# ScalarE scratch ordering between the threshold-count and squared-sum passes of an attention plus quantised FFN kernel

A Trainium2 kernel in raw Bass, reviewed for correctness before it was run.

## The reference

~~~python
import numpy as np
import jax
import jax.numpy as jnp
def _softmax(x, axis=-1):
    return jax.nn.softmax(x, axis=axis)
def _gelu(x):
    return jax.nn.gelu(x, approximate=True)
def _silu(x):
    return jax.nn.silu(x)
def _sigmoid(x):
    return jax.nn.sigmoid(x)
def _layernorm(x, axis=-1, eps=1e-05):
    m = jnp.mean(x, axis=axis, keepdims=True)
    v = jnp.var(x, axis=axis, keepdims=True)
    return (x - m) / jnp.sqrt(v + eps)
def _scatter_add(tgt, idx, src, axis=0):
    return tgt.at[idx].add(src)
def _segment_sum(src, seg, n):
    return jax.ops.segment_sum(src, seg, n)
kernel_name = 'mk_xattn_ffn_d1_seqx_r4_c53b2c'
def setup_inputs(seed: int=0):
    np.random.seed(seed)
    _w = jnp.asarray
    def _rec_inputs():
        import jax
        import jax.numpy as jnp
        _rk = jax.random.key(seed)
        x = 0.5 + 0.2887 * jax.random.normal(jax.random.fold_in(_rk, 1), (4, 512, 512), jnp.float32)
        _lenS = 512 - jax.random.randint(jax.random.fold_in(_rk, 7), (4,), 0, max(1, 512 // 4) + 1, jnp.int32)
        _lenS2 = 512 - jax.random.randint(jax.random.fold_in(_rk, 8), (4,), 0, max(1, 512 // 4) + 1, jnp.int32)
        _ctx_512P = jax.random.normal(jax.random.fold_in(_rk, 11), (4, 16, 128), jnp.float32)
        _ctx_512c = jax.random.dirichlet(jax.random.fold_in(_rk, 511), 0.3 * jnp.ones((16,), jnp.float32), (4, 512))
        _ctx_512t = jnp.einsum('bsk,bkd->bsd', _ctx_512c, _ctx_512P)
        _ctx_512t = _ctx_512t * jax.lax.rsqrt(jnp.mean(jnp.square(_ctx_512t)) + 1e-12) * 0.953939
        ctx_512 = -0.000392918 + 0.999932 * (_ctx_512t + 0.3 * jax.random.normal(jax.random.fold_in(_rk, 611), (4, 512, 128), jnp.float32))
        return (x, ctx_512)
    x, ctx_512 = _rec_inputs()
    def _L0_xattn_setup():
        import jax, jax.numpy as jnp
        import numpy as np
        B, N, D = (16, 512, 128)
        H = 4
        TOP_K_RATIO = 0.3
        key = jax.random.key(seed)
        k1, k2, k3, k4 = jax.random.split(key, 4)
        h = jax.random.normal(k1, (B, N, D), dtype=jnp.float32)
        adj_raw = jax.random.uniform(k2, (B, N, N), dtype=jnp.float32)
        lim = 1.0 / np.sqrt(D)
        Wq = jax.random.uniform(k3, (D, D), minval=-lim, maxval=lim, dtype=jnp.float32)
        Wk = jax.random.uniform(k4, (D, D), minval=-lim, maxval=lim, dtype=jnp.float32)
        gamma_raw = jnp.float32(-0.85)
        return {'h': h, 'adj_raw': adj_raw, 'Wq': Wq, 'Wk': Wk, 'gamma_raw': gamma_raw}
    _L0_xattn_all = _L0_xattn_setup()
    _L0_xattn_in = {k: v for k, v in _L0_xattn_all.items() if k in ('Wq', 'Wk', 'gamma_raw')}
    del _L0_xattn_all
    def _L0_ffn_setup():
        import jax, jax.numpy as jnp
        import numpy as np
        EPS = 1e-05
        RMS_EPS = 1e-06
        def _rmsnorm(x):
            return x * jax.lax.rsqrt(jnp.mean(x * x, axis=-1, keepdims=True) + RMS_EPS)
        def _act_quant(x):
            scale = 127.0 / jnp.clip(jnp.max(jnp.abs(x), axis=-1, keepdims=True), EPS)
            q = jnp.round(jnp.clip(x * scale, -128.0, 127.0)) / scale
            return x + jax.lax.stop_gradient(q - x)
        def _weight_quant(w):
            scale = 1.0 / jnp.clip(jnp.mean(jnp.abs(w)), EPS)
            q = jnp.round(jnp.clip(w * scale, -1.0, 1.0)) / scale
            return w + jax.lax.stop_gradient(q - w)
        def _bitlinear(x, w):
            xq = _act_quant(_rmsnorm(x))
            wq = _weight_quant(w)
            return jnp.einsum('bsi,oi->bso', xq, wq)
        key = jax.random.key(seed)
        k1, k2, k3, k4 = jax.random.split(key, 4)
        B, S, D, F = (2, 512, 512, 2048)
        x = jax.random.normal(k1, (B, S, D), dtype=jnp.float32)
        w_gate = jax.random.normal(k2, (F, D), dtype=jnp.float32) * 0.02
        w_up = jax.random.normal(k3, (F, D), dtype=jnp.float32) * 0.02
        w_down = jax.random.normal(k4, (D, F), dtype=jnp.float32) * 0.02
        return {'x': x, 'w_gate': w_gate, 'w_up': w_up, 'w_down': w_down}
    _L0_ffn_all = _L0_ffn_setup()
    _L0_ffn_in = {k: v for k, v in _L0_ffn_all.items() if k in ('w_gate', 'w_up', 'w_down')}
    del _L0_ffn_all
    return {'x': x, 'ctx_512': ctx_512, 'L0_xattn_Wq': _L0_xattn_in['Wq'], 'L0_xattn_Wk': _L0_xattn_in['Wk'], 'L0_xattn_gamma_raw': _L0_xattn_in['gamma_raw'], 'L0_ffn_w_gate': _L0_ffn_in['w_gate'], 'L0_ffn_w_up': _L0_ffn_in['w_up'], 'L0_ffn_w_down': _L0_ffn_in['w_down']}
def reference(x, ctx_512, L0_xattn_Wq, L0_xattn_Wk, L0_xattn_gamma_raw, L0_ffn_w_gate, L0_ffn_w_up, L0_ffn_w_down):
    import jax
    import jax.numpy as jnp
    def _L0_xattn_ref(h, adj_raw, Wq, Wk, gamma_raw):
        import jax, jax.numpy as jnp
        import numpy as np
        B, N, D = (16, 512, 128)
        H = 4
        TOP_K_RATIO = 0.3
        b, n, dm = h.shape
        d = dm // H
        Q = (h @ Wq.T).reshape(b, n, H, d).transpose(0, 2, 1, 3)
        K = (h @ Wk.T).reshape(b, n, H, d).transpose(0, 2, 1, 3)
        sim = jnp.einsum('bhnd,bhmd->bnm', Q, K) / (jnp.sqrt(jnp.float32(d)) * H)
        k = max(1, int(n * TOP_K_RATIO))
        topk_vals = jax.lax.top_k(sim, k)[0]
        threshold = topk_vals[:, :, -1:]
        sparse_mask = (sim >= threshold).astype(sim.dtype)
        A_learned = jax.nn.sigmoid(sim) * sparse_mask
        A_learned = (A_learned + jnp.swapaxes(A_learned, -1, -2)) * 0.5
        gamma = jax.nn.sigmoid(gamma_raw)
        return (1.0 - gamma) * adj_raw + gamma * A_learned
    def _L0_ffn_ref(x, w_gate, w_up, w_down):
        import jax, jax.numpy as jnp
        import numpy as np
        EPS = 1e-05
        RMS_EPS = 1e-06
        def _rmsnorm(x):
            return x * jax.lax.rsqrt(jnp.mean(x * x, axis=-1, keepdims=True) + RMS_EPS)
        def _act_quant(x):
            scale = 127.0 / jnp.clip(jnp.max(jnp.abs(x), axis=-1, keepdims=True), EPS)
            q = jnp.round(jnp.clip(x * scale, -128.0, 127.0)) / scale
            return x + jax.lax.stop_gradient(q - x)
        def _weight_quant(w):
            scale = 1.0 / jnp.clip(jnp.mean(jnp.abs(w)), EPS)
            q = jnp.round(jnp.clip(w * scale, -1.0, 1.0)) / scale
            return w + jax.lax.stop_gradient(q - w)
        def _bitlinear(x, w):
            xq = _act_quant(_rmsnorm(x))
            wq = _weight_quant(w)
            return jnp.einsum('bsi,oi->bso', xq, wq)
        gate = jax.nn.silu(_bitlinear(x, w_gate))
        up = _bitlinear(x, w_up)
        return _bitlinear(gate * up, w_down)
    x = x + _L0_xattn_ref(ctx_512, _layernorm(x, axis=-1), L0_xattn_Wq, L0_xattn_Wk, L0_xattn_gamma_raw)
    x = x + _L0_ffn_ref(_layernorm(x, axis=-1), L0_ffn_w_gate, L0_ffn_w_up, L0_ffn_w_down)
    return x
_drawn_inputs = setup_inputs
def setup_inputs(seed=0):
    import zlib
    import numpy as np
    out = dict(_drawn_inputs(seed))
    spreads = {}
    factors = {}
    for name, (base, spread) in spreads.items():
        noise = np.random.default_rng([zlib.crc32(name.encode()), seed]).standard_normal(out[name].shape)
        drawn = base * np.exp(spread * noise) if base else spread * noise
        out[name] = jnp.asarray(drawn.astype(out[name].dtype))
    for name, factor in factors.items():
        out[name] = (out[name] * factor).astype(out[name].dtype)
    return out
~~~

## The kernel before

This version failed with a data race:

~~~text
RaceCondition: Single-core race (core 0)
WRITE(junk_s) without proper synchronization with prior op WRITE(junk_s) which is Activation instruction #100, but this WRITE is only synchronized with Activation instructions through #99.
Prior Instruction I-1529 : ACT Activation wait:S[thr_act]>=9 out=[dt.int8@junk_s_set:[[2048, 128], [1, 512]], dt.float32@srch_set+12:[[32, 128], [1, 1]]] in=[dt.float32@sim_set:[[2048, 128], [1, 512]], dt.float32@srch_set+4:[[32, 128], [1, 1]], 1, 0] func=ActivationFunctionType.Sign  update:S[cnt_act]++1
Current Instruction I-1540 : ACT Activation wait:S[xc_ready]>=5 out=[dt.int8@junk_s_set:[[2048, 128], [1, 512]], dt.float32@xs_set+8:[[48, 128], [1, 1]]] in=[dt.float32@xc_set:[[2048, 128], [1, 512]], 0, 1, 0] func=ActivationFunctionType.Square  update:S[ssx_ready]++1
~~~

~~~python
from contextlib import ExitStack
import concourse.bass as bass
from concourse import mybir
P = 128
F32 = mybir.dt.float32
BF16 = mybir.dt.bfloat16
I32 = mybir.dt.int32
I8 = mybir.dt.int8
ALU = mybir.AluOpType
ACT = mybir.ActivationFunctionType
AX = mybir.AxisListType
RMAX = bass.bass_isa.ReduceOp.max
MAGIC = 12582912.0
BIG = 3.0e38
HEADS, TOP_K_RATIO = 4, 0.3
LN_EPS, RMS_EPS, Q_EPS = 1e-5, 1e-6, 1e-5
def build(nc, x, ctx_h, Wq, Wk, gamma_raw, w_gate, w_up, w_down, out):
    B, N, D = x.shape
    DM = ctx_h.shape[2]
    F = w_gate.shape[0]
    NT = N // P
    KD = D // P
    NU = F // 512
    KF = F // P
    TILES = B * NT
    GROUP = 2048
    K_TOP = max(1, int(N * TOP_K_RATIO))
    SIM_SCALE = 1.0 / (float(DM // HEADS) ** 0.5 * HEADS)
    AIM = K_TOP - 4.5
    START_Z = 0.525
    STEPS = (1 / 170, 1 / 250, 1 / 250, 1 / 500)
    LAST_STEP = 24
    LEAD = 9
    BISECTIONS = 300
    assert NT == 4 and DM == P and NU == 4 and N == D == 512
    with ExitStack() as stack:
        def sb(name, shape, dt=F32):
            return stack.enter_context(nc.sbuf_tensor(name, shape, dt))
        def ps(name, shape, dt=F32):
            return stack.enter_context(nc.psum_tensor(name, shape, dt))
        def sem(name):
            return stack.enter_context(nc.semaphore(name))
        X = sb("X", [P, B, NT, D])
        C = sb("C", [P, B, NT, DM])
        WgT = sb("WgT", [P, F // P, KD, P], BF16)
        WuT = sb("WuT", [P, F // P, KD, P], BF16)
        WdT = sb("WdT", [P, KF, D], BF16)
        identf = sb("identf", [P, P])
        onesf = sb("onesf", [P, P])
        wqk = sb("wqk", [P, 2, DM])
        M = sb("M", [P, DM])
        iota8 = sb("iota8", [P, 8])
        halfc = sb("halfc", [P, 8])
        gam = sb("gam", [P, 8])
        wsum = sb("wsum", [P, 3, 4])
        wm = sb("wm", [P, 3])
        ws = sb("ws", [P, 3])
        S0 = sb("S0", [P, 4 * GROUP])
        S1 = sb("S1", [P, 4 * GROUP])
        wq_b = sb("wq_b", [P, 2, GROUP], BF16)
        S0b = S0[:, :].bitcast(BF16)
        hq = S0b[:, 0:2 * F].rearrange("p (a f) -> p a f", a=2)
        hqT = S0b[:, 2 * F:4 * F].rearrange("p (a k m) -> p a k m", a=2, k=KF)
        junk_w = WdT[:, :, :].rearrange("p k d -> p (k d)").rearrange("p (g f) -> p g f", g=4)
        h = S1[:, 0:2 * F].rearrange("p (a f) -> p a f", a=2)
        yh = S1[:, 2 * F:3 * F]
        sg = S1[:, 3 * F:3 * F + 1024].rearrange("p (a f) -> p a f", a=2)
        junk_a = S1[:, 3 * F + 1024:4 * F].bitcast(I8).rearrange("p (a f) -> p a f", a=4)
        hT = sb("hT", [P, N])
        GT = sb("GT", [P, N])
        sim = sb("sim", [P, NT, N])
        xc = sb("xc", [P, NT, N])
        sig_a = sb("sig_a", [P, NT, N])
        sig_b = wq_b[:, :, :].rearrange("p a f -> p (a f)").bitcast(F32).rearrange("p (t n) -> p t n", t=NT)
        SIG = [sig_a, sig_a, sig_b, sig_a]
        mask = sb("mask", [P, N])
        below = sb("below", [P, N])
        junk_s = sb("junk_s", [P, NT, N], I8)
        qx = sb("qx", [P, NT, D], BF16)
        xqT = sb("xqT", [P, NT, KD, P], BF16)
        bnx = sb("bnx", [P, NT, 6])
        mvx = sb("mvx", [P, NT, 2])
        bns = sb("bns", [P, NT, 6])
        mvs = sb("mvs", [P, NT, 2])
        lnc = sb("lnc", [P, 4, NT])
        srch = sb("srch", [P, 8, NT])
        sd, nthr, thr_t, cs, c_fin, idx, thr, ptmp = (srch[:, k, :] for k in range(8))
        m8 = sb("m8", [P, NT, 8])
        pick = sb("pick", [P, NT, 8])
        miss = sb("miss", [P, 2])
        flag = sb("flag", [P, 2])
        brk = sb("brk", [P, 8])
        xs = sb("xs", [P, 12, NT])
        sumx, nmean, ssx, amx, var_x, rr, m_x, dx, inv_x, qsx, su_x = (xs[:, k, :] for k in range(11))
        gsc = sb("gsc", [P, 2, NT])
        usc = sb("usc", [P, 2, NT])
        su2 = sb("su2", [P, 2, NT])
        ssh = sb("ssh", [P, 4, 2])
        am4 = sb("am4", [P, 4, NU])
        amh = sb("amh", [P, 4])
        hsc = sb("hsc", [P, 8])
        qh = sb("qh", [P, 4])
        dh = sb("dh", [P, 4])
        G = [ps(f"G{k}", [P, 512]) for k in range(2)]
        U = [ps(f"U{k}", [P, 512]) for k in range(2)]
        DN = ps("DN", [P, 512])
        AT = ps("AT", [P, 512])
        SIM = ps("SIM", [P, 512])
        TR = ps("TR", [P, 512])
        TRB = [TR, AT]
        s_small = sem("s_small")
        s_ctx = sem("s_ctx")
        s_xin = [sem(f"s_xin{k}") for k in range(B)]
        s_win = [[sem(f"s_win{w}_{g}") for g in range(4)] for w in range(3)]
        s_const = sem("s_const")
        s_wabs = sem("s_wabs")
        s_wtot = sem("s_wtot")
        s_wscale = sem("s_wscale")
        s_wy_act = sem("s_wy_act")
        s_wy_pool = sem("s_wy_pool")
        dve_step = sem("dve_step")
        s_wq = sem("s_wq")
        s_wtg = [sem(f"s_wtg{k}") for k in range(2)]
        s_m = sem("s_m")
        s_msb = sem("s_msb")
        s_gam = sem("s_gam")
        s_gamc = sem("s_gamc")
        ctxT_psum = sem("ctxT_psum")
        hT_ready = sem("hT_ready")
        gt_psum = sem("gt_psum")
        GT_ready = sem("GT_ready")
        sim_psum = sem("sim_psum")
        sim_ready = sem("sim_ready")
        sig_ready = sem("sig_ready")
        xstat = sem("xstat")
        simstat = sem("simstat")
        thr_act = sem("thr_act")
        thr_dve = sem("thr_dve")
        cnt_act = sem("cnt_act")
        miss_ready = sem("miss_ready")
        flag_ready = sem("flag_ready")
        a_ready = sem("a_ready")
        w_ready = sem("w_ready")
        aT_psum = sem("aT_psum")
        x1_ready = sem("x1_ready")
        xc_ready = sem("xc_ready")
        ssx_ready = sem("ssx_ready")
        amx_ready = sem("amx_ready")
        rr_ready = sem("rr_ready")
        qsx_ready = sem("qsx_ready")
        xcoef = sem("xcoef")
        yx_ready = sem("yx_ready")
        qx_ready = sem("qx_ready")
        xqT_ready = [sem(f"xqT_ready{k}") for k in range(NT)]
        g_psum = sem("g_psum")
        u_psum = sem("u_psum")
        silu_done = sem("silu_done")
        mul_done = sem("mul_done")
        ssh_ready = sem("ssh_ready")
        amh_ready = sem("amh_ready")
        hcoef = sem("hcoef")
        yh_ready = sem("yh_ready")
        hq_ready = sem("hq_ready")
        hqT_ready = [sem(f"hqT_ready{k}") for k in range(2)]
        down_psum = sem("down_psum")
        final_done = sem("final_done")
        s_out = sem("s_out")
        W_ORDER = [(0, 2, 1, 3), (2, 3, 0, 1), (0, 1, 2, 3)]
        STAGE = [S0, S1, S0]
        block = stack.enter_context(nc.Block())
        def attention_slot(attn, slot):
            for a in range(1, B):
                k = slot + LEAD - NU * NT * (a - 1)
                if 0 <= k <= LAST_STEP:
                    attn(a, k)
        @block.sync
        def _(sp):
            sp.dma_start(C[:, :, :, :], ctx_h.rearrange("b (t p) d -> p b t d", p=P)).then_inc(s_ctx, 16)
            sp.dma_start(wqk[:, 0, :], Wq).then_inc(s_small, 16)
            sp.dma_start(wqk[:, 1, :], Wk).then_inc(s_small, 16)
            sp.dma_start(gam[:, 0:1], gamma_raw.to_broadcast([P, 1])).then_inc(s_small, 16)
            sp.dma_start(X[:, 0], x[0].rearrange("(t p) d -> p t d", p=P)).then_inc(s_xin[0], 16)
            for w, src in ((0, w_gate), (1, w_up)):
                for g in range(4):
                    sp.dma_start(STAGE[w][:, g * GROUP:(g + 1) * GROUP].rearrange("p (c d) -> p c d", d=D),
                                 src[g * 512:(g + 1) * 512, :].rearrange("(c p) d -> p c d", p=P)
                                 ).then_inc(s_win[w][g], 16)
            for k in range(1, B):
                sp.dma_start(X[:, k], x[k].rearrange("(t p) d -> p t d", p=P)).then_inc(s_xin[k], 16)
            def w_transposes(w, dst):
                for m, g in enumerate(W_ORDER[w]):
                    n = 4 * w + m
                    sp.wait_ge(s_wq, n + 1)
                    if n >= 1:
                        sp.wait_ge(s_wtg[(n - 1) % 2], 16 * ((n - 1) // 2 + 1))
                    if w < 2:
                        o = dst[:, 4 * g:4 * g + 4].rearrange("p c k m -> p (c k) m")
                    else:
                        o = dst[:, :, g * P:(g + 1) * P]
                    sp.dma_start_transpose(o, wq_b[:, n % 2, :]).then_inc(s_wtg[n % 2], 16)
                    if w == 0:
                        sp.dma_start(S0[:, g * GROUP:(g + 1) * GROUP],
                                     w_down[g * P:(g + 1) * P, :]).then_inc(s_win[2][g], 16)
            def xq(a):
                for j in range(NT):
                    sp.wait_ge(qx_ready, NT * a + j + 1)
                    if a:
                        sp.wait_ge(u_psum, NU * (NT * (a - 1) + j + 1))
                    sp.dma_start_transpose(xqT[:, j], qx[:, j, :]).then_inc(xqT_ready[j], 16)
            def store(i):
                sp.wait_ge(final_done, i + 1)
                b, t = divmod(i, NT)
                sp.dma_start(out[b, t * P:(t + 1) * P, :], X[:, b, t, :]).then_inc(s_out, 16)
            w_transposes(0, WgT)
            w_transposes(1, WuT)
            xq(0)
            w_transposes(2, WdT)
            for i in range(TILES):
                if i % NT == NT - 2 and i + 2 < TILES:
                    xq(i // NT + 1)
                sp.wait_ge(hq_ready, i + 1)
                if i >= 2:
                    sp.wait_ge(down_psum, i - 1)
                sp.dma_start_transpose(hqT[:, i % 2], hq[:, i % 2, :]).then_inc(hqT_ready[i % 2], 16)
                if i >= 2:
                    store(i - 2)
            store(TILES - 2)
            store(TILES - 1)
            sp.wait_ge(s_out, 16 * TILES)
        @block.tensor
        def _(pe):
            def pre(a):
                if a >= 2:
                    pe.wait_ge(x1_ready, NT * (a - 1))
                for j in range(NT):
                    last = nc.tensor.transpose(AT[:, j * P:(j + 1) * P], C[:, a, j, :], identf[:, :])
                last.then_inc(ctxT_psum, 1)
            def pre_g(a):
                pe.wait_ge(hT_ready, a + 1)
                nc.tensor.matmul(AT[:, :], M[:, :], hT[:, :], start=True, stop=True).then_inc(gt_psum, 1)
            def sims(a, js):
                for j in js:
                    if j == 0:
                        pe.wait_ge(GT_ready, a + 1)
                    if NT * a + j:
                        pe.wait_ge(sim_ready, NT * a + j)
                    nc.tensor.matmul(SIM[:, :], GT[:, j * P:(j + 1) * P], hT[:, :],
                                     start=True, stop=True).then_inc(sim_psum, 1)
            def a_transposes(a, js):
                pe.wait_ge(a_ready, NT * a + NT)
                for j in js:
                    if j == 1 and a + 1 < B:
                        pe.wait_ge(GT_ready, a + 2)
                    if NT * a + j >= 2:
                        pe.wait_ge(x1_ready, NT * a + j - 1)
                    for s in range(NT):
                        last = nc.tensor.transpose(TRB[j % 2][:, s * P:(s + 1) * P], SIG[a][:, s, j * P:(j + 1) * P],
                                                   identf[:, :])
                    last.then_inc(aT_psum, 1)
            def attn_mid(a, k):
                if k in (1, 2):
                    sims(a, (2 * k - 1,))
            def attn(a, k):
                if k in (0, 1):
                    sims(a, (2 * k,))
                elif k == 9 and a + 1 < B:
                    pre(a + 1)
                elif k == 11 and a + 1 < B:
                    pre_g(a + 1)
                elif k in (18, 19):
                    a_transposes(a, (2 * k - 36, 2 * k - 35))
            def gate_up(i, n):
                b, t = divmod(i, NT)
                u = NU * i + n
                if n == 0:
                    pe.wait_ge(xqT_ready[t], 16 * (b + 1))
                if u >= 2:
                    pe.wait_ge(silu_done, u - 1)
                for k in range(KD):
                    last = nc.tensor.matmul(G[u % 2][:, :], xqT[:, t, k, :], WgT[:, 4 * n:4 * n + 4, k, :],
                                            start=(k == 0), stop=(k == KD - 1))
                last.then_inc(g_psum, 1)
                attention_slot(attn_mid, u)
                if u >= 2:
                    pe.wait_ge(mul_done, u - 1)
                for k in range(KD):
                    last = nc.tensor.matmul(U[u % 2][:, :], xqT[:, t, k, :], WuT[:, 4 * n:4 * n + 4, k, :],
                                            start=(k == 0), stop=(k == KD - 1))
                last.then_inc(u_psum, 1)
            def down(i):
                pe.wait_ge(hqT_ready[i % 2], 16 * (i // 2 + 1))
                if i:
                    pe.wait_ge(final_done, i)
                for k in range(KF):
                    last = nc.tensor.matmul(DN[:, :], hqT[:, i % 2, k, :], WdT[:, k, :],
                                            start=(k == 0), stop=(k == KF - 1))
                last.then_inc(down_psum, 1)
            pe.wait_ge(s_small, 48)
            pe.wait_ge(s_const, 5)
            nc.tensor.matmul(TR[:, 0:DM], wqk[:, 0, :], wqk[:, 1, :], start=True, stop=True).then_inc(s_m, 1)
            pe.wait_ge(s_ctx, 16)
            pre(0)
            pe.wait_ge(s_msb, 1)
            pre_g(0)
            sims(0, range(NT))
            def w_total(w):
                pe.wait_ge(s_wabs, 4 * (w + 1))
                if w:
                    pe.wait_ge(s_wscale, w)
                nc.tensor.matmul(DN[:, 0:4], onesf[:, :], wsum[:, w, :], start=True, stop=True).then_inc(s_wtot, 1)
            w_total(0)
            w_total(1)
            attn(0, 9)
            attn(0, 11)
            attn(0, 18)
            attn(0, 19)
            sims(1, range(NT))
            w_total(2)
            pe.wait_ge(s_wtg[0], 16 * 4)
            pe.wait_ge(s_wtg[1], 16 * 4)
            for i in range(TILES):
                for n in range(NU):
                    gate_up(i, n)
                    if n == 1 and i >= 2:
                        if i == 2:
                            pe.wait_ge(s_wtg[0], 16 * 6)
                            pe.wait_ge(s_wtg[1], 16 * 6)
                        down(i - 2)
                    attention_slot(attn, NU * i + n)
            down(TILES - 2)
            down(TILES - 1)
        @block.scalar
        def _(act):
            A = nc.scalar.activation
            def evac_hT(a):
                act.wait_ge(ctxT_psum, a + 1)
                A(hT[:, :], AT[:, :], ACT.Copy).then_inc(hT_ready, 1)
            def evac_GT(a):
                act.wait_ge(gt_psum, a + 1)
                A(GT[:, :], AT[:, :], ACT.Copy).then_inc(GT_ready, 1)
            def sims(a, js):
                for j in js:
                    act.wait_ge(sim_psum, NT * a + j + 1)
                    if a:
                        act.wait_ge(a_ready, NT * (a - 1) + j + 1)
                    if j == 0 and a in (1, 3):
                        act.wait_ge(aT_psum, NT * min(a, 2))
                        act.wait_ge(w_ready, NT * min(a, 2))
                    if j == 0 and a == 2:
                        act.wait_ge(s_wtg[0], 16 * 6)
                        act.wait_ge(s_wtg[1], 16 * 6)
                    A(sim[:, j, :], SIM[:, :], ACT.Copy)
                    A(SIG[a][:, j, :], SIM[:, :], ACT.Tanh, scale=0.5).then_inc(sim_ready, 1)
            def counts(a, r):
                act.wait_ge(thr_act, 4 * a + r + 1)
                for j in range(NT):
                    A(junk_s[:, j, :], sim[:, j, :], ACT.Sign, bias=nthr[:, j:j + 1],
                      accum_out=cs[:, j:j + 1]).then_inc(cnt_act, 1)
            def x_squares(a):
                for j in range(NT):
                    act.wait_ge(xc_ready, NT * a + j + 1)
                    A(junk_s[:, j, :], xc[:, j, :], ACT.Square, accum_out=ssx[:, j:j + 1]).then_inc(ssx_ready, 1)
            def attn_first(a, k):
                if k in (1, 2):
                    sims(a, (2 * k - 2,))
                elif k == 10 and a + 1 < B:
                    evac_hT(a + 1)
                elif k == 12 and a + 1 < B:
                    evac_GT(a + 1)
            def attn(a, k):
                if k in (1, 2):
                    sims(a, (2 * k - 1,))
                elif k in (4, 6, 8, 10):
                    counts(a, (k - 4) // 2)
                elif k == 21:
                    x_squares(a)
            def silu(i, n):
                b, t = divmod(i, NT)
                u = NU * i + n
                act.wait_ge(g_psum, u + 1)
                if n == 0:
                    act.wait_ge(xcoef, b + 1)
                if u >= 2:
                    act.wait_ge(mul_done, u - 1)
                A(sg[:, u % 2, :], G[u % 2][:, :], ACT.Silu, scale=gsc[:, b % 2, t:t + 1]).then_inc(silu_done, 1)
            def squares(i, half):
                act.wait_ge(mul_done, NU * i + 2 * half + 2)
                if i >= 4 and half == 0:
                    act.wait_ge(hcoef, i - 3)
                A(junk_a[:, 2 * (i % 2) + half, :], h[:, i % 2, half * 1024:(half + 1) * 1024], ACT.Square,
                  accum_out=ssh[:, i % 4, half:half + 1]).then_inc(ssh_ready, 1)
            def scale_h(i):
                act.wait_ge(hcoef, i + 1)
                if i:
                    act.wait_ge(hq_ready, i)
                A(yh, h[:, i % 2, :], ACT.Identity, bias=halfc[:, 3:4],
                  scale=qh[:, i % 4:i % 4 + 1]).then_inc(yh_ready, 1)
            def w_abs(w, groups):
                for g in groups:
                    act.wait_ge(s_win[w][g], 16)
                    A(junk_w[:, g, :], STAGE[w][:, g * GROUP:(g + 1) * GROUP], ACT.Abs,
                      accum_out=wsum[:, w, g:g + 1]).then_inc(s_wabs, 1)
            def w_scale(w, groups):
                act.wait_ge(s_wscale, w + 1)
                for g in groups:
                    seg = STAGE[w][:, g * GROUP:(g + 1) * GROUP]
                    A(seg, seg, ACT.Identity, bias=halfc[:, 3:4], scale=ws[:, w:w + 1]).then_inc(s_wy_act, 1)
            act.wait_ge(s_small, 48)
            A(gam[:, 1:2], gam[:, 0:1], ACT.Tanh, scale=0.5).then_inc(s_gam, 1)
            act.wait_ge(s_m, 1)
            A(M[:, :], TR[:, 0:DM], ACT.Copy, scale=SIM_SCALE).then_inc(s_msb, 1)
            evac_hT(0)
            evac_GT(0)
            sims(0, range(NT))
            act.wait_ge(s_const, 5)
            counts(0, 0)
            w_abs(0, (0, 1))
            counts(0, 1)
            w_scale(0, (0,))
            counts(0, 2)
            w_scale(0, (1,))
            w_abs(1, (0,))
            counts(0, 3)
            w_abs(1, (1,))
            w_scale(1, (0, 1))
            evac_hT(1)
            evac_GT(1)
            w_abs(2, (0, 1))
            sims(1, range(NT))
            x_squares(0)
            w_abs(2, (2, 3))
            counts(1, 0)
            counts(1, 1)
            counts(1, 2)
            for i in range(TILES):
                for n in range(NU):
                    attention_slot(attn_first, NU * i + n)
                    silu(i, n)
                    if n == 0 and i:
                        squares(i - 1, 1)
                    if n == 2:
                        squares(i, 0)
                        if i:
                            scale_h(i - 1)
                    attention_slot(attn, NU * i + n)
            squares(TILES - 1, 1)
            scale_h(TILES - 1)
        @block.vector
        def _(dve):
            V = nc.vector
            def sim_stats(a, js):
                for j in js:
                    dve.wait_ge(sim_ready, NT * a + j + 1)
                    V.bn_stats(bns[:, j, :], sim[:, j, :])
                dve.drain()
                for j in js:
                    last = V.bn_aggr(mvs[:, j, :], bns[:, j, :])
                last.then_inc(simstat, 1)
            def x_stats(a, js):
                if js[0] == 0:
                    dve.wait_ge(s_xin[a], 16)
                for j in js:
                    V.bn_stats(bnx[:, j, :], X[:, a, j, :])
                dve.drain()
                for j in js:
                    last = V.bn_aggr(mvx[:, j, :], bnx[:, j, :])
                last.then_inc(xstat, 1)
            chain = [0]
            def mark(ins):
                ins.then_inc(dve_step, 1)
                chain[0] += 1
                return chain[0]
            def rank_count(j, t_col):
                return mark(V.tensor_scalar(mask[:, :], sim[:, j, :], t_col, None, ALU.is_ge, ALU.add,
                                            accum_out=c_fin[:, j:j + 1]))
            def rank_below(j):
                return mark(V.scalar_tensor_tensor(below[:, :], mask[:, :], -BIG, sim[:, j, :], ALU.mult, ALU.add))
            def rank_max(j):
                return mark(V.max(m8[:, j, :], below[:, :]))
            def rank(a, j, between):
                if j == 0:
                    dve.wait_ge(thr_dve, a + 1)
                n = rank_count(j, thr_t[:, j:j + 1])
                between()
                dve.wait_ge(dve_step, n)
                n = rank_below(j)
                dve.wait_ge(dve_step, n)
                rank_max(j)
            def note_misses(a):
                V.tensor_scalar(idx, c_fin, AIM, None, ALU.subtract)
                dve.drain()
                V.tensor_reduce(miss[:, 0:1], idx, AX.X, ALU.max, apply_absolute_value=True)
                dve.drain()
                V.tensor_scalar(miss[:, 1:2], miss[:, 0:1], 4.0, None, ALU.is_gt).then_inc(miss_ready, 1)
            def threshold(a):
                V.tensor_scalar(idx, c_fin, -1.0, float(K_TOP - 1), ALU.mult, ALU.add)
                dve.drain()
                V.tensor_scalar(idx, idx, 0.0, 7.0, ALU.max, ALU.min)
                dve.drain()
                for j in range(NT):
                    V.scalar_tensor_tensor(pick[:, j, :], iota8[:, :], idx[:, j:j + 1], m8[:, j, :],
                                           ALU.is_equal, ALU.mult)
                dve.drain()
                V.tensor_reduce(thr, pick[:, :, :], AX.X, ALU.add)
                dve.drain()
            def masked(a, js):
                for j in js:
                    dve.wait_ge(sig_ready, NT * a + j + 1)
                    V.scalar_tensor_tensor(SIG[a][:, j, :], sim[:, j, :], thr[:, j:j + 1], SIG[a][:, j, :],
                                           ALU.is_ge, ALU.mult).then_inc(a_ready, 1)
            def x1(a, js):
                for j in js:
                    dve.wait_ge(w_ready, NT * a + j + 1)
                    dve.wait_ge(aT_psum, NT * a + j + 1)
                    V.scalar_tensor_tensor(X[:, a, j, :], TRB[j % 2][:, :], 1.0, X[:, a, j, :], ALU.mult, ALU.add,
                                           accum_out=sumx[:, j:j + 1]).then_inc(x1_ready, 1)
            def x_absmax(a, js):
                for j in js:
                    dve.wait_ge(xc_ready, NT * a + j + 1)
                    V.tensor_reduce(amx[:, j:j + 1], xc[:, j, :], AX.X, ALU.max, apply_absolute_value=True)
                dve.drain()
            def x_coef(a):
                dve.wait_ge(rr_ready, a + 1)
                V.tensor_tensor(m_x, rr, amx, ALU.mult)
                dve.drain()
                V.tensor_scalar(dx, m_x, Q_EPS, 1.0 / 127.0, ALU.max, ALU.mult)
                dve.drain()
                V.reciprocal(inv_x, dx)
                dve.drain()
                V.tensor_tensor(qsx, rr, inv_x, ALU.mult).then_inc(qsx_ready, 1)
                V.tensor_scalar(gsc[:, a % 2, :], dx, wm[:, 0:1], None, ALU.mult)
                V.tensor_scalar(usc[:, a % 2, :], dx, wm[:, 1:2], None, ALU.mult)
                dve.drain()
                V.scalar_tensor_tensor(su2[:, a % 2, :], usc[:, a % 2, :], 1.0 / F, usc[:, a % 2, :],
                                       ALU.mult, ALU.mult).then_inc(xcoef, 1)
            def attn(a, k, between=None):
                if k in (2, 3):
                    sim_stats(a, (2 * k - 4, 2 * k - 3))
                elif k in (5, 6):
                    x_stats(a, (2 * k - 10, 2 * k - 9))
                elif k in (11, 12, 13, 14):
                    rank(a, k - 11, between or (lambda: None))
                    if k == 14:
                        dve.drain()
                        note_misses(a)
                elif k == 16:
                    general_path(a)
                    threshold(a)
                    masked(a, (0, 1))
                elif k == 17:
                    masked(a, (2, 3))
                elif k in (19, 20):
                    x1(a, (2 * k - 38, 2 * k - 37))
                elif k in (21, 22):
                    x_absmax(a, (2 * k - 42, 2 * k - 41))
                elif k == 23:
                    x_coef(a)
            def general_path(a):
                dve.wait_ge(flag_ready, a + 1)
                missed = dve.value_load(flag[0:1, 0:1].bitcast(I32))
                lo, hi, mid, c, up, dl, dr = (brk[:, k:k + 1] for k in range(7))
                with dve.If(missed != 0):
                    for j in range(NT):
                        V.tensor_reduce(lo, sim[:, j, :], AX.X, ALU.min)
                        V.tensor_reduce(hi, sim[:, j, :], AX.X, ALU.max)
                        V.tensor_reduce(dl, sim[:, j, :], AX.X, ALU.max, apply_absolute_value=True)
                        dve.drain()
                        V.tensor_scalar(dl, dl, 1e-6, 1e-37, ALU.mult, ALU.add)
                        dve.drain()
                        V.tensor_tensor(hi, dl, hi, ALU.add)
                        dve.drain()
                        with dve.Fori(0, BISECTIONS):
                            V.tensor_scalar(dl, lo, 0.5, None, ALU.mult)
                            dve.drain()
                            V.scalar_tensor_tensor(mid, hi, 0.5, dl, ALU.mult, ALU.add)
                            dve.drain()
                            V.tensor_scalar(mask[:, :], sim[:, j, :], mid, None, ALU.is_ge, ALU.add, accum_out=c)
                            dve.drain()
                            V.tensor_scalar(up, c, float(K_TOP), None, ALU.is_ge)
                            V.tensor_scalar(dr, c, float(K_TOP), None, ALU.is_lt)
                            dve.drain()
                            V.copy_predicated(lo, up.bitcast(I32), mid)
                            V.copy_predicated(hi, dr.bitcast(I32), mid)
                            dve.drain()
                        V.tensor_scalar(mask[:, :], sim[:, j, :], hi, None, ALU.is_ge, ALU.add,
                                        accum_out=c_fin[:, j:j + 1])
                        dve.drain()
                        V.scalar_tensor_tensor(below[:, :], mask[:, :], -BIG, sim[:, j, :], ALU.mult, ALU.add)
                        dve.drain()
                        V.max(m8[:, j, :], below[:, :])
                        dve.drain()
            def mul(i, n):
                u = NU * i + n
                dve.wait_ge(silu_done, u + 1)
                dve.wait_ge(u_psum, u + 1)
                if n == 0 and i >= 2:
                    dve.wait_ge(yh_ready, i - 1)
                V.tensor_tensor(h[:, i % 2, n * 512:(n + 1) * 512], U[u % 2][:, :], sg[:, u % 2, :],
                                ALU.mult).then_inc(mul_done, 1)
            def h_absmax(i, n):
                dve.wait_ge(mul_done, NU * i + n + 1)
                V.tensor_reduce(am4[:, i % 4, n:n + 1], h[:, i % 2, n * 512:(n + 1) * 512], AX.X, ALU.max,
                                apply_absolute_value=True)
                if n == NU - 1:
                    dve.drain()
                    V.tensor_reduce(amh[:, i % 4:i % 4 + 1], am4[:, i % 4, :], AX.X, ALU.max).then_inc(amh_ready, 1)
            def final(i):
                b, t = divmod(i, NT)
                dve.wait_ge(down_psum, i + 1)
                dve.wait_ge(hcoef, i + 1)
                V.scalar_tensor_tensor(X[:, b, t, :], DN[:, :], dh[:, i % 4:i % 4 + 1], X[:, b, t, :],
                                       ALU.mult, ALU.add).then_inc(final_done, 1)
            def w_scale(w):
                dve.wait_ge(s_wtot, w + 1)
                V.tensor_reduce(wm[:, w:w + 1], DN[:, 0:4], AX.X, ALU.add)
                dve.drain()
                V.tensor_scalar(wm[:, w:w + 1], wm[:, w:w + 1], 1.0 / (F * D), Q_EPS, ALU.mult, ALU.max)
                dve.drain()
                V.reciprocal(ws[:, w:w + 1], wm[:, w:w + 1]).then_inc(s_wscale, 1)
            w_done = [0]
            def w_abs(w, groups):
                for g in groups:
                    dve.wait_ge(s_win[w][g], 16)
                    V.tensor_reduce(wsum[:, w, g:g + 1], STAGE[w][:, g * GROUP:(g + 1) * GROUP], AX.X, ALU.add,
                                    apply_absolute_value=True).then_inc(s_wabs, 1)
            def w_quant(w, groups):
                for g in groups:
                    n = w_done[0]
                    w_done[0] += 1
                    if w < 2 and g < 2:
                        dve.wait_ge(s_wy_act, 2 * w + g + 1)
                    else:
                        dve.wait_ge(s_wy_pool, (2 * w + g - 1) if w < 2 else (4 + g + 1))
                    if n >= 2:
                        dve.wait_ge(s_wtg[n % 2], 16 * (n // 2))
                    V.tensor_scalar(wq_b[:, n % 2, :], STAGE[w][:, g * GROUP:(g + 1) * GROUP], -MAGIC, 1.0,
                                    ALU.add, ALU.min)
                    dve.drain()
                    V.tensor_scalar(wq_b[:, n % 2, :], wq_b[:, n % 2, :], -1.0, None, ALU.max).then_inc(s_wq, 1)
            attn(0, 2)
            attn(0, 3)
            attn(0, 5)
            attn(0, 6)
            w_abs(0, (2, 3))
            w_scale(0)
            w_quant(0, (0, 2, 1, 3))
            w_abs(1, (2, 3))
            for k in (11, 12, 13):
                attn(0, k)
            w_scale(1)
            attn(0, 14)
            w_quant(1, (2,))
            attn(0, 16)
            attn(0, 17)
            w_quant(1, (3, 0))
            attn(0, 19)
            attn(0, 20)
            w_quant(1, (1,))
            attn(0, 21)
            attn(0, 22)
            attn(0, 23)
            w_scale(2)
            for k in (2, 3, 5, 6):
                attn(1, k)
            for i in range(TILES):
                for n in range(NU):
                    u = NU * i + n
                    mul(i, n)
                    before = (lambda: h_absmax((u - 1) // NU, (u - 1) % NU)) if u else (lambda: None)
                    ranked = any(11 <= u + LEAD - NU * NT * (a - 1) < 15 for a in range(1, B))
                    if not ranked:
                        before()
                    if n == 2 and i >= 2:
                        final(i - 2)
                    attention_slot(lambda a, k: attn(a, k, before), u)
                    if u < 4:
                        w_quant(2, (u,))
            h_absmax(TILES - 1, NU - 1)
            final(TILES - 2)
            final(TILES - 1)
        @block.gpsimd
        def _(pool):
            G_ = nc.gpsimd
            rsq, root, recip = halfc[:, 0:1], halfc[:, 1:2], halfc[:, 2:3]
            def bc(col, n):
                return col.to_broadcast([P, n])
            G_.memset(identf[:, :], 0.0)
            G_.memset(onesf[:, :], 1.0).then_inc(s_const, 1)
            for k, v in enumerate((-0.5, 0.5, -1.0, MAGIC)):
                G_.memset(halfc[:, k:k + 1], v)
            for k in range(8):
                G_.memset(iota8[:, k:k + 1], float(k))
            pool.drain()
            G_.affine_select(out=identf[:, :], in_=identf[:, :], compare_op=ALU.not_equal, fill=1.0,
                             base=0, pattern=[[-1, P]], channel_multiplier=1).then_inc(s_const, 4)
            pool.wait_ge(s_gam, 1)
            G_.tensor_scalar(gam[:, 2:3], gam[:, 1:2], 0.125, 0.125, ALU.mult, ALU.add)
            G_.tensor_scalar(gam[:, 3:4], gam[:, 1:2], -0.5, 0.5, ALU.mult, ALU.add)
            pool.drain()
            def sigmoids(a, js):
                for j in js:
                    pool.wait_ge(sim_ready, NT * a + j + 1)
                    G_.tensor_scalar(SIG[a][:, j, :], SIG[a][:, j, :], gam[:, 2:3], gam[:, 2:3],
                                     ALU.mult, ALU.add).then_inc(sig_ready, 1)
            def first_threshold(a):
                pool.wait_ge(simstat, 2 * a + 2)
                G_.tensor_tensor(sd, mvs[:, :, 1], bc(root, NT), ALU.pow)
                pool.drain()
                G_.tensor_scalar(ptmp, sd, -START_Z, 0.0, ALU.mult, ALU.add)
                pool.drain()
                G_.tensor_tensor(nthr, ptmp, mvs[:, :, 0], ALU.subtract).then_inc(thr_act, 1)
            def update(a, r):
                pool.wait_ge(cnt_act, NT * (4 * a + r) + NT)
                g = STEPS[r] / 2
                G_.tensor_scalar(ptmp, cs, N - 2 * AIM, g, ALU.add, ALU.mult)
                pool.drain()
                G_.tensor_tensor(ptmp, ptmp, sd, ALU.mult)
                pool.drain()
                last = G_.tensor_tensor(nthr, nthr, ptmp, ALU.subtract)
                if r < 3:
                    last.then_inc(thr_act, 1)
                else:
                    pool.drain()
                    G_.tensor_scalar(thr_t, nthr, -1.0, 0.0, ALU.mult, ALU.add).then_inc(thr_dve, 1)
            def ln_coef(a):
                pool.wait_ge(xstat, 2 * a + 2)
                G_.tensor_scalar(lnc[:, 3, :], mvx[:, :, 1], LN_EPS, 1.0, ALU.add, ALU.mult)
                pool.drain()
                G_.tensor_tensor(lnc[:, 0, :], lnc[:, 3, :], bc(rsq, NT), ALU.pow)
                pool.drain()
                G_.tensor_scalar(lnc[:, 3, :], lnc[:, 0, :], gam[:, 3:4], 0.0, ALU.mult, ALU.add)
                pool.drain()
                G_.tensor_scalar(lnc[:, 1, :], lnc[:, 3, :], 1.0, 1.0, ALU.mult, ALU.add)
                G_.tensor_tensor(lnc[:, 2, :], lnc[:, 3, :], mvx[:, :, 0], ALU.mult)
                pool.drain()
                G_.tensor_scalar(lnc[:, 2, :], lnc[:, 2, :], -1.0, 0.0, ALU.mult, ALU.add)
                pool.drain()
            def lnx(a, js):
                for j in js:
                    G_.tensor_scalar(X[:, a, j, :], X[:, a, j, :], lnc[:, 1, j:j + 1], lnc[:, 2, j:j + 1],
                                     ALU.mult, ALU.add)
            def add_a(a, js):
                pool.drain()
                for j in js:
                    pool.wait_ge(a_ready, NT * a + j + 1)
                    G_.tensor_tensor(X[:, a, j, :], X[:, a, j, :], SIG[a][:, j, :], ALU.add).then_inc(w_ready, 1)
            def centre(a, js):
                for j in js:
                    pool.wait_ge(x1_ready, NT * a + j + 1)
                    G_.tensor_scalar(nmean[:, j:j + 1], sumx[:, j:j + 1], -1.0 / D, 0.0, ALU.mult, ALU.add)
                    pool.drain()
                    G_.tensor_scalar(xc[:, j, :], X[:, a, j, :], nmean[:, j:j + 1], 1.0,
                                     ALU.add, ALU.mult).then_inc(xc_ready, 1)
            def x_rr(a):
                pool.wait_ge(ssx_ready, NT * a + NT)
                G_.tensor_scalar(var_x, ssx, (1.0 + RMS_EPS) / D, LN_EPS * RMS_EPS, ALU.mult, ALU.add)
                pool.drain()
                G_.tensor_tensor(rr, var_x, bc(rsq, NT), ALU.pow).then_inc(rr_ready, 1)
            def x_round(a, js):
                pool.wait_ge(qsx_ready, a + 1)
                for j in js:
                    G_.tensor_scalar(xc[:, j, :], xc[:, j, :], qsx[:, j:j + 1], MAGIC, ALU.mult, ALU.add)
                    pool.drain()
                    if a:
                        pool.wait_ge(xqT_ready[j], 16 * a)
                    G_.tensor_scalar(qx[:, j, :], xc[:, j, :], -MAGIC, 1.0, ALU.add, ALU.mult).then_inc(qx_ready, 1)
            def any_miss(a):
                pool.wait_ge(miss_ready, a + 1)
                G_.partition_all_reduce(flag[:, 0:1], miss[:, 1:2], P, RMAX).then_inc(flag_ready, 1)
            def attn(a, k):
                if k == 2:
                    sigmoids(a, (0, 1))
                elif k == 3:
                    sigmoids(a, (2, 3))
                    first_threshold(a)
                elif k in (4, 6, 8, 10):
                    update(a, (k - 4) // 2)
                elif k == 7:
                    ln_coef(a)
                elif k in (9, 11):
                    lnx(a, (k - 9, k - 8))
                elif k == 14:
                    any_miss(a)
                elif k in (16, 17):
                    add_a(a, (2 * k - 32, 2 * k - 31))
                elif k in (19, 20):
                    centre(a, (2 * k - 38, 2 * k - 37))
                elif k == 22:
                    x_rr(a)
                elif k in (23, 24):
                    x_round(a, (2 * k - 46, 2 * k - 45))
            def h_coef(i):
                b, t = divmod(i, NT)
                c = i % 4
                su, su2f = usc[:, b % 2, t:t + 1], su2[:, b % 2, t:t + 1]
                v0, v1, r, sr, m, inv = (hsc[:, n:n + 1] for n in range(6))
                if t == 0:
                    pool.wait_ge(xcoef, b + 1)
                pool.wait_ge(ssh_ready, 2 * i + 2)
                G_.tensor_scalar(v0, ssh[:, c, 0:1], su2f, RMS_EPS, ALU.mult, ALU.add)
                pool.drain()
                G_.tensor_scalar(v1, ssh[:, c, 1:2], su2f, v0, ALU.mult, ALU.add)
                pool.drain()
                G_.tensor_tensor(r, v1, rsq, ALU.pow)
                pool.drain()
                G_.tensor_tensor(sr, r, su, ALU.mult)
                pool.drain()
                pool.wait_ge(amh_ready, i + 1)
                G_.tensor_scalar(m, amh[:, c:c + 1], sr, Q_EPS, ALU.mult, ALU.max)
                pool.drain()
                G_.tensor_tensor(inv, m, recip, ALU.pow)
                if i >= 4:
                    pool.wait_ge(final_done, i - 3)
                G_.tensor_scalar(dh[:, c:c + 1], m, 1.0 / 127.0, wm[:, 2:3], ALU.mult, ALU.mult)
                pool.drain()
                G_.tensor_scalar(qh[:, c:c + 1], inv, sr, 127.0, ALU.mult, ALU.mult).then_inc(hcoef, 1)
            def h_round(i):
                pool.wait_ge(yh_ready, i + 1)
                if i >= 2:
                    pool.wait_ge(hqT_ready[i % 2], 16 * (i // 2))
                G_.tensor_scalar(hq[:, i % 2, :], yh, -MAGIC, 1.0, ALU.add, ALU.mult).then_inc(hq_ready, 1)
            def w_scale(w, groups):
                pool.wait_ge(s_wscale, w + 1)
                for g in groups:
                    seg = STAGE[w][:, g * GROUP:(g + 1) * GROUP]
                    G_.tensor_scalar(seg, seg, ws[:, w:w + 1], MAGIC, ALU.mult, ALU.add).then_inc(s_wy_pool, 1)
            attn(0, 2)
            attn(0, 3)
            attn(0, 4)
            w_scale(0, (2,))
            attn(0, 6)
            w_scale(0, (3,))
            attn(0, 7)
            attn(0, 8)
            attn(0, 9)
            attn(0, 10)
            attn(0, 11)
            w_scale(1, (2,))
            attn(0, 14)
            w_scale(1, (3,))
            for k in (16, 17, 19, 20, 22, 23, 24):
                attn(0, k)
            attn(1, 2)
            attn(1, 3)
            attn(1, 4)
            w_scale(2, (0, 1))
            attn(1, 6)
            w_scale(2, (2, 3))
            attn(1, 7)
            attn(1, 8)
            for i in range(TILES):
                for n in range(NU):
                    if n == 1 and i:
                        h_coef(i - 1)
                    if n == 3 and i:
                        if i == 1:
                            pool.wait_ge(s_wq, 12)
                        h_round(i - 1)
                    attention_slot(attn, NU * i + n)
            h_coef(TILES - 1)
            h_round(TILES - 1)
_INS = ["x", "ctx_512", "L0_xattn_Wq", "L0_xattn_Wk", "L0_xattn_gamma_raw", "L0_ffn_w_gate", "L0_ffn_w_up",
        "L0_ffn_w_down"]
def kernel(**inputs):
    import numpy as _np
    import concourse.bacc as _bacc
    from concourse import mybir as _mybir
    from concourse.bass_utils import run_bass_kernel_spmd as _run
    nc = _bacc.Bacc("TRN2", target_bir_lowering=False, num_devices=1)
    arrays, args = {}, []
    for name in _INS:
        a = _np.ascontiguousarray(inputs[name])
        if a.ndim == 0:
            a = a.reshape(1, 1)
        arrays[f"in_{name}"] = a
        args.append(nc.dram_tensor(f"in_{name}", a.shape, _mybir.dt.from_np(a.dtype), kind="ExternalInput").ap())
    shape = arrays["in_x"].shape
    args.append(nc.dram_tensor("out_0", shape, _mybir.dt.float32, kind="ExternalOutput").ap())
    build(nc, *args)
    r = _run(nc, [arrays], core_ids=[0])
    return r.results[0]["out_0"]
~~~

## The change

The Sign counting passes and the Square passes on ScalarE share the `junk_s` scratch as a discarded main output, and the software pipeline interleaves them across batches. The change orders each such pair by having ScalarE wait on the completion counts those passes already raise. `x_squares` waits on `cnt_act` for the next batch's first count pass, and selected `counts` calls wait on `ssx_ready` for the preceding square pass. No new buffer, semaphore or increment is needed, and the schedule stays as it was.

~~~diff
--- before.py
+++ after.py
@@ -352,12 +352,16 @@
                     A(sim[:, j, :], SIM[:, :], ACT.Copy)
                     A(SIG[a][:, j, :], SIM[:, :], ACT.Tanh, scale=0.5).then_inc(sim_ready, 1)
             def counts(a, r):
                 act.wait_ge(thr_act, 4 * a + r + 1)
+                if (a, r) in ((1, 0), (2, 1), (3, 1)):
+                    act.wait_ge(ssx_ready, NT * a)
                 for j in range(NT):
                     A(junk_s[:, j, :], sim[:, j, :], ACT.Sign, bias=nthr[:, j:j + 1],
                       accum_out=cs[:, j:j + 1]).then_inc(cnt_act, 1)
             def x_squares(a):
+                if 1 <= a < B - 1:
+                    act.wait_ge(cnt_act, NT * (4 * (a + 1) + 1))
                 for j in range(NT):
                     act.wait_ge(xc_ready, NT * a + j + 1)
                     A(junk_s[:, j, :], xc[:, j, :], ACT.Square, accum_out=ssx[:, j:j + 1]).then_inc(ssx_ready, 1)
             def attn_first(a, k):
~~~

## The check

The check is the build for the chip, then a run in the instruction-level simulator with its race detector on. The run must end, and the outputs must be finite and agree with the reference within bounds. The ways it can end:

A. it passes
B. a data race: two accesses to the same memory (SBUF, PSUM or DRAM) that nothing orders, a PSUM bank conflict among them
C. a semaphore race: a wait that different increments can meet, or an increment or clear that is not ordered with a wait and can change what the wait sees
D. deadlock or hang: instructions wait on each other for ever, whether the build finds the cycle, the simulator stops, or the run times out
E. NaN or inf turns up in an output or on the way
F. wrong values: finite, but they differ from the reference by more than the check allows
G. a read of memory that was never written or still holds another tile's data, or an access out of bounds
H. the build refuses the kernel: no space, an operand or instruction that the hardware rules do not allow, or a check of the builder such as low-precision accumulation
I. the chip stops the program with an error

## The review, before the run

**Order of `junk_s` writes on ScalarE.** With `LEAD = 9`, batch 1 runs step k at slot k-9, batch 2 at k+7 and batch 3 at k+23. The sequence is counts(0,0..3), x_squares(0), counts(1,0..2), then counts(1,3) at slot 1. After that come counts(2,0) at 11, x_squares(1) at 12, counts(2,1) at 13, counts(2,2) at 15 and counts(2,3) at 17. Batch 3 repeats this at 27, 28, 29, 31 and 33, and x_squares(3) is at 44.

**Each adjacent pair.**
- counts(a,r) to counts(a,r+1): `thr_act` comes from Pool `update`, which waited for `cnt_act` at 4(4a+r)+4. Safe.
- counts(a,3) to counts(a+1,0): `first_threshold(a+1)` follows `update(a,3)` in Pool order. Safe.
- counts(0,3) to x_squares(0), and counts(3,3) to x_squares(3): `xc_ready` is raised after `update(a,3)` on Pool. The guard `1 <= a < B - 1` may leave these two out.
- x_squares(0) to counts(1,0): `x_rr(0)` precedes `first_threshold(1)`, so the added `ssx_ready` wait at 4 is redundant and already reachable.
- counts(2,0) to x_squares(1), the reported pair: the new wait is 4·(4·2+1) = 36, exactly the total after counts(2,0). For a=2 it is 52, the total after counts(3,0).
- x_squares(1) to counts(2,1): `ssx_ready` at 8, all four squares. For (3,1) it is 12.

**Deadlock from the new waits.** Every awaited increment belongs to an earlier ScalarE instruction, so none can block itself. x_squares(1) also needs `xc_ready` at 8, from Pool slot 11, which needs x1(1) on VectorE at slot 11. None of those needs x_squares(1). The tightest SP point is `xq(1)` at i=2, which holds hqT(2) until `u_psum` reaches 16. PE asks for hqT(2) only in down(2) at slot 17. `xq(2)` and `xq(3)` behave the same way 16 and 32 slots later.

**Semaphores.** `cnt_act` and `ssx_ready` are raised only by ScalarE, are monotonic and are never cleared. `dve_step` already uses a same-engine wait in this way.

**Buffers whose reuse comes after the old failure point.**
- `cs`, `nthr`, `ssx`: `thr_act`, `cnt_act` and `xc_ready` cover the rewrites.
- `sim` for batch 3: `a_ready` at 8+j+1 covers the last VectorE read. ScalarE's own reads are known complete through `cnt_act`, Pool and `thr_dve`.
- `sig_a` reused by batch 3: `aT_psum` at 8 and `w_ready` at 8. `sig_b` over `wq_b`: both `s_wtg` at 96.
- `AT`: pre(3) waits `x1_ready` at 8, and a_transposes(2) with j=1 waits `GT_ready` at 4. `TR` is guarded by `x1_ready` at NT·a+j-1.
- `hT` and `GT`: ScalarE has already waited `sim_psum` for every earlier reader.
- `xc`: Pool learns of the Square reads in `x_rr` and of the absmax reads through `qsx_ready`.
- `qx`, `xqT`, `hq`, `hqT`: `xqT_ready`, `u_psum`, `hqT_ready` and `down_psum` counts match.
- `gsc`, `usc`, `su2` by a%2: x_coef(2) at slot 30 follows final(3) at slot 22, which waited `hcoef` at 4.
- `junk_a`: squares(i) follows scale_h(i-2), whose `hcoef` wait proves squares(i-2) finished. `ssh`, `qh` and `dh` by i%4 are covered by `hcoef`, `yh_ready` and `final_done`.
- `mask` and `below`: `dve_step` counts include the preceding `rank_max`.

**Numerics.** The diff changes no arithmetic. The fused layernorm plus rmsnorm form, (1+RMS_EPS)·v + LN_EPS·RMS_EPS, is right. The 0.125·(1+tanh) gate and the magic-number rounding also agree with the reference. The int8 scratch is never read.

**Least trust.** The weakest place is the batch 2 and 3 overlap from slot 13 onward, which the stopped run may never have reached. The data-dependent `general_path` comes next. Its dependent steps are separated by drains, and no missing edge was found.

A 0.88, B 0.06, C 0.01, D 0.02, E 0.00, F 0.02, G 0.00, H 0.01, I 0.00

Forecast: A

## The result

The version passed the check.

## Why

**The reported pair.** The failed run's prior write waits `S[thr_act]>=9`. By `act.wait_ge(thr_act, 4 * a + r + 1)` that is counts(2,0), and its accumulator lands in the first column of `cs`. The current write waits `S[xc_ready]>=5`, which is x_squares(1), j=0. Both write `junk_s[:, 0, :]` on ScalarE.

Nothing ScalarE had waited for by then covered counts(2,0). With `LEAD = 9`, counts(2,0) stands at slot 11 and x_squares(1) at slot 12. Pool raises `xc_ready` for batch 1 at slots 10 and 11. In slot 11 `for a in range(1, B)` visits batch 1 first, so even the last of those increments precedes update(2,0), which waits for counts(2,0). The detector therefore called two in-order writes of one engine a race.

**The new wait in x_squares.** `act.wait_ge(cnt_act, NT * (4 * (a + 1) + 1))` gives 36 for a=1. `cnt_act` rises by 4 per pass, and counts(2,0) is the ninth pass, so 36 is its exact total. For a=2 the value is 52, the total after counts(3,0). Without the `+ 1` it would be 32, the total after counts(1,3), and the reported pair would stay unordered.

**The other direction.** counts(2,1) follows x_squares(1). Its `thr_act` value of 10 comes from update(2,0), at Pool slot 11, while x_rr(1), which waits for the squares, is at slot 13. By the code, `act.wait_ge(ssx_ready, NT * a)` with the value 8 is what supplies that order. The (3,1) case has the same shape with 12.

**The guard.** Its bounds keep the kernel from hanging.
- For a=0 the formula gives 20, but counts(1,0) comes after x_squares(0) in ScalarE's program. ScalarE would wait for its own later instructions.
- For a=3 it gives 68, while sixteen passes raise `cnt_act` only to 64.
- Both omitted cases are ordered already: Pool raises `xc_ready` for batches 0 and 3 after update(a,3), which waited for all four passes of that batch.

Listing (2,0) in place of (2,1) would also hang. ScalarE would wait at slot 11 for squares that it issues at slot 12. These slips are not run; they follow from the counts.

**No new cycle.** Each added wait names increments of instructions earlier in ScalarE's own order. x_squares(1) still needs batch 1's `centre` on Pool and `x1` on VectorE, and neither needs x_squares(1).

**Numerics.** The change adds only waits. `junk_s` is never read; the useful outputs are `cs` and `ssx`.

**What the runs decide.** The earlier run shows the missing edge at one pair, and the passing run shows that the changed version as a whole meets the check. They do not show that each added wait is needed. The code makes the (1,0) wait redundant, because x_rr(0) precedes first_threshold(1) on Pool. The printed message names one pair and says nothing of the later ones. Nothing printed tells whether the branch in `general_path` was taken.

## On a chip

No chip run is shown. The Trainium skill's page "ScalarE: Activation LUTs" says that activation functions are piecewise cubics fitted to per-function error budgets; without a chip run, the agreement of the Tanh and Silu values with the reference on silicon remains open. Whether the earlier version's unordered writes would have done harm there is not run either, though by the code `junk_s` is never read.

## The review in hindsight

The forecast was right. The deciding step was the pair-by-pair list of `junk_s` writers in ScalarE's program order, followed by numbers: "the new wait is 4·(4·2+1) = 36, exactly the total after counts(2,0)", and `ssx_ready` at 8 for the way back. That list also showed why counts(0,3), counts(3,3) and the pass-to-pass pairs needed nothing new, since Pool's `update`, `first_threshold` and `centre` carry the order. The deadlock paragraph then checked that each awaited increment lies earlier on the same engine.

One point was left short. The review said that the guard "may leave these two out", which is true but understates it: at a=0 and a=3 the wait would have hung the kernel, with 20 reachable only by later ScalarE passes and 68 above the final 64. Its report that no missing edge was found in `general_path` rests on one sentence about drains, and the pass does not show whether that branch ran.

## What to carry to other kernels

A scratch output that nobody reads is still a write: the race detector reported two writes by one engine, in program order, because no semaphore joined them. When an engine is made to wait on its own counter, list that buffer's writers, and its readers if it has any, in program order, compute the counter's total after the earlier access, and check both directions of the alternation. Then test the first and last trips separately, because there the same formula can ask for a later instruction or for a value above the final total.
